# A change to a kernel

A Trainium2 kernel in Tile. Each change is traced through the code before it is run; then its result is given, and at the end why.

## The inputs

The reference program's inputs, by name, type and shape:

~~~text
x: float32 [128, 128, 128, 1]
L0_tok_w1: float32 [8, 8, 1, 64]
L0_tok_g1: float32 [64]
L0_tok_b1: float32 [64]
L0_tok_m1: float32 [64]
L0_tok_v1: float32 [64]
L0_tok_w2: float32 [4, 4, 64, 256]
L0_tok_g2: float32 [256]
L0_tok_b2: float32 [256]
L0_tok_m2: float32 [256]
L0_tok_v2: float32 [256]
L0_attn_Wq: float32 [256, 256]
L0_attn_Wk: float32 [256, 256]
L0_attn_Wv: float32 [256, 256]
L0_attn_w_mlp: float32 [32]
L0_attn_b_mlp: float32 [1]
L0_ffn_norm_w: float32 [256]
L0_ffn_router_w: float32 [4, 256]
L0_ffn_router_b: float32 [4]
L0_ffn_qkv_w: float32 [4, 192, 64]
L0_ffn_proj_w: float32 [4, 64, 64]
L0_ffn_proj_b: float32 [4, 64]
L0_ffn_out_w: float32 [256, 256]
L1_attn_Wq: float32 [256, 256]
L1_attn_bq: float32 [256]
L1_attn_Wk: float32 [256, 256]
L1_attn_bk: float32 [256]
L1_attn_Wv: float32 [256, 256]
L1_attn_bv: float32 [256]
L1_ffn_gate_w: float32 [256, 8]
L1_ffn_gate_b: float32 [8]
L1_ffn_w1: float32 [8, 256, 1024]
L1_ffn_b1: float32 [8, 1024]
L1_ffn_w2: float32 [8, 1024, 256]
L1_ffn_b2: float32 [8, 256]
~~~

## The kernel

This version passes the check below. Parts that the changes do not touch are left out, as marked.

~~~python
from contextlib import ExitStack
import numpy as np
import concourse.bass as bass
import concourse.tile as tile
from concourse import mybir
from concourse.bass_types import dram_disjoint_views
from concourse.masks import make_identity
from concourse._compat import with_exitstack
F32 = mybir.dt.float32
I32 = mybir.dt.int32
AF = mybir.ActivationFunctionType
ALU = mybir.AluOpType
AX = mybir.AxisListType
PSUM = bass.MemoryType.PSUM
DRAM = bass.MemoryType.DRAM
P = 128
B = 128
T = 64
D = 256
LN_EPS = 1e-5
BN_EPS = 1e-3
E, CAP, F = 8, 1280, 1024
class Ctx:
    def __init__(self, tc, const):
        nc = tc.nc
        self.tc, self.nc = tc, nc
        self.gf = const.tile([P, T], F32, name="gf")
        self.sidx = const.tile([P, T], I32, name="sidx")
        self.gidx = const.tile([P, T], I32, name="gidx")
        self.ident = const.tile([P, P], F32, name="ident")
        make_identity(nc, self.ident)
        self.nhalf = const.tile([P, T], F32, name="nhalf")
        nc.vector.memset(self.nhalf, -0.5)
    def buffers(self, big):
        self.x0 = big.tile([P, B * T], F32, name="x0")
        self.x1 = big.tile([P, B * T], F32, name="x1")
    def halves(self, order):
        return [x.rearrange("p (t b) -> p t b", b=B) for x in (self.x0, self.x1)]
def bcast(ap, axis, n):
    v = ap.unsqueeze(axis)
    shape = list(v.shape)
    shape[axis] = n
    return v.to_broadcast(shape)
def ln_stats(c, pool, src, n, tag):
    nc = c.nc
    mv = pool.tile([P, n, 2], F32, tag=f"mv{tag}", name=f"mv{tag}")
    rs = pool.tile([P, n], F32, tag=f"rs{tag}", name=f"rs{tag}")
    st = pool.tile([P, n, 6], F32, tag=f"st{tag}", name=f"st{tag}")
    for i in range(n):
        nc.vector.bn_stats(st[:, i, :], src[:, i, :])
    for i in range(n):
        nc.vector.bn_aggr(mv[:, i, :], st[:, i, :])
    nc.vector.tensor_scalar_add(rs, mv[:, :, 1], LN_EPS)
    nc.gpsimd.tensor_tensor(rs, rs, c.nhalf[:, :n], ALU.pow)
    return mv, rs
def ln_chunk(c, pool, src, n, dst, tag):
    mv, rs = ln_stats(c, pool, src, n, tag)
    for i in range(n):
        c.nc.vector.tensor_scalar(
            dst[:, i, :], src[:, i, :], mv[:, i, 0:1], rs[:, i : i + 1], ALU.subtract, ALU.mult
        )
def transpose_chunk(c, psum, xn, t0, n, order):
    nc = c.nc
    dst = c.halves(order)
    for fc in range(2):
        for i0 in range(0, n, 4):
            pt = psum.tile([P, 4, B], F32, tag="pt", name="pt")
            for i in range(4):
                nc.tensor.transpose(pt[:, i, :], xn[:, i0 + i, fc * P : (fc + 1) * P], c.ident)
            nc.scalar.copy(dst[fc][:, t0 + i0 : t0 + i0 + 4, :], pt)
def tokenizer(c, x, w1, bn1, w2, bn2):
    tc, nc, h2 = c.tc, c.nc, c.h2
    with (
        tc.tile_pool(name="tw", bufs=1) as wp,
        tc.tile_pool(name="tx", bufs=3) as xp,
        tc.tile_pool(name="ta", bufs=6) as ap_,
        tc.tile_pool(name="tp1", bufs=3, space=PSUM) as ps1,
        tc.tile_pool(name="tp2", bufs=4, space=PSUM) as ps2,
    ):
        w1bd = wp.tile([P, P], F32, name="w1bd")
        nc.gpsimd.memset(w1bd, 0.0)
        bnv1 = wp.tile([P, 4], F32, name="bnv1")
        bnv2 = wp.tile([P, 4, 4], F32, name="bnv2")
# ... lines 84 to 86 left out
        w2s = wp.tile([P, 8, D], F32, name="w2s")
# ... lines 88 to 91 left out
        def scale_offset(bnv, shape, name):
            s = wp.tile(shape, F32, name=f"s{name}")
            o = wp.tile(shape, F32, name=f"o{name}")
            nc.vector.tensor_scalar_add(s, bnv(3), BN_EPS)
            nc.gpsimd.tensor_tensor(s, s, c.nhalf[:, 0 : shape[1]], ALU.pow)
            nc.vector.tensor_mul(s, s, bnv(0))
            nc.vector.tensor_mul(o, bnv(2), s)
            nc.vector.tensor_sub(o, bnv(1), o)
            return s, o
        s1, o1 = scale_offset(lambda i: bnv1[:, i : i + 1], [P, 1], "1")
        s2, o2 = scale_offset(lambda i: bnv2[:, i, :], [P, 4], "2")
        inner, outer = {}, {}
        def conv1(ph):
            xt = xp.tile([P, 8, B], F32, tag="xt", name="xt")
            nc.sync.dma_start(xt, x[ph])
            a = ap_.tile([P, 8, B], F32, tag="a", name="a")
            d = ap_.tile([P, 8, B], F32, tag="d", name="d")
            for hf in range(2):
                pa = ps1.tile([P, 4, B], F32, tag="pa", name="pa")
                nc.tensor.matmul(pa, w1bd, xt[:, hf * 4 : hf * 4 + 4, :], start=True, stop=True)
                nc.scalar.activation(
                    a[:, hf * 4 : hf * 4 + 4, :], pa, AF.Identity, bias=o1, scale=s1
                )
            nc.gpsimd.memset(d[0:64, 0, :], 0.0)
            nc.gpsimd.memset(d[64:128, 7, :], 0.0)
            nc.vector.tensor_copy(d[0:64, 1:8, :], a[64:128, 0:7, :])
            nc.vector.tensor_copy(d[64:128, 0:7, :], a[0:64, 1:8, :])
            inner[ph], outer[ph] = a, d
        def conv2(oh):
            rows = [(kh, 2 * oh - 1 + kh) for kh in range(4) if 0 <= 2 * oh - 1 + kh < 16]
            taps = [(k * 4 + kh, src[ph]) for kh, ph in rows for k, src in ((0, inner), (1, outer))]
            for ab in range(4):
                pc = ps2.tile([P, 8, B // 2], F32, tag="pc", name="pc")
                for n, (k, src) in enumerate(taps):
                    for par in range(2):
                        r = slice(par * 64, par * 64 + 64)
                        nc.tensor.matmul(
                            pc[r],
                            w2s[:, k, ab * 64 : ab * 64 + 64],
                            src[:, :, r],
# ... lines 132 to 134 left out
                f = ab // 2 * 128 + oh * 16 + ab % 2 * 8
                o, i = h2[:, :, f : f + 8], pc.rearrange("p w n -> p n w")
                if ab % 2:
                    nc.vector.tensor_scalar(
                        o, i, s2[:, ab : ab + 1], o2[:, ab : ab + 1], ALU.mult, ALU.add
                    )
                else:
                    nc.scalar.activation(
                        o, i, AF.Identity, bias=o2[:, ab : ab + 1], scale=s2[:, ab : ab + 1]
                    )
        for ph in range(16):
            conv1(ph)
            if ph >= 2 and ph % 2 == 0:
                conv2(ph // 2 - 1)
        conv2(7)
def relu_attention(c, wqkv, wmlp, bmlp):
    tc, nc, h2 = c.tc, c.nc, c.h2
    NB = 16
    NP = NB // 2
    with (
        tc.tile_pool(name="aw", bufs=1) as wp,
        tc.tile_pool(name="an", bufs=2) as np_,
        tc.tile_pool(name="ab", bufs=2) as bp,
        tc.tile_pool(name="aat", bufs=1) as atp,
        tc.tile_pool(name="amv", bufs=3) as mvp,
        tc.tile_pool(name="amg", bufs=5) as mgp,
        tc.tile_pool(name="ae", bufs=3) as ep,
        tc.tile_pool(name="aps", bufs=2, space=PSUM) as pss,
        tc.tile_pool(name="apc", bufs=2, space=PSUM) as psc,
        tc.tile_pool(name="apq", bufs=3, space=PSUM) as psq,
        tc.tile_pool(name="apt", bufs=1, space=PSUM) as pst,
    ):
        w = wp.tile([P, 2, 3 * D], F32, name="w")
        nc.sync.dma_start(w, wqkv.rearrange("(c p) n -> p c n", p=P))
        wide = wp.tile([P, 2, 56], F32, name="wide")
        nc.gpsimd.memset(wide, 0.0)
        for g in range(8):
            nc.sync.dma_start(wide[g % 4 * 32 : g % 4 * 32 + 32, g // 4, 24 + g : 25 + g], wmlp)
        bm = wp.tile([P, 1], F32, name="bm")
        nc.sync.dma_start(bm, bmlp.partition_broadcast(P))
        def summed(dst, i, hf, part, start, stop):
            j, s = i % 4 * 32, 24 - i // 4 * 8
            nc.tensor.matmul(
                dst[j : j + 32], wide[:, hf, s : s + 32], part, start=start, stop=stop
            )
        def direct(i, hf):
            return i // 4 == 2 or (i // 4 == 3 and (hf == 0 or i % 4 == 2))
        def prepare(b0, blk):
            p0 = b0 // 2
            blk.xT = xT = bp.tile([P, 2, NP, P], F32, tag="xT", name="xT")
            blk.k = k = bp.tile([P, 2, NB, T], F32, tag="k", name="k")
            blk.v = v = bp.tile([P, NP, D], F32, tag="v", name="v")
            mv, rs = ln_stats(c, np_, h2[:, p0 : p0 + NP, :], NP, "a")
            nb = np_.tile([P, NP], F32, tag="nb", name="nb")
            nc.vector.scalar_tensor_tensor(nb, mv[:, :, 0], -1.0, rs, ALU.mult, ALU.mult)
            yield
            for n0 in range(0, NP, 2):
                xn = np_.tile([P, 2, D], F32, tag="xn", name="xn")
# ... lines 193 to 197 left out
                pt = psq.tile([P, 2, 2, P], F32, tag="pq", name="pt")
                for fc in range(2):
                    for n in range(2):
                        nc.tensor.transpose(pt[:, fc, n], xn[:, n, fc * P : fc * P + P], c.ident)
                nc.scalar.copy(xT[:, :, n0 : n0 + 2], pt)
                if n0 == 2:
                    yield
            yield
            for s in range(0, NP, 4):
                for fo in range(2):
                    pq = psq.tile([P, 8, T], F32, tag="pq", name="pk")
                    for fi in range(2):
                        nc.tensor.matmul(
                            pq.rearrange("p i t -> p (i t)"),
                            w[:, fi, D + fo * P : D + (fo + 1) * P],
                            xT[:, fi, s : s + 4, :].rearrange("p n t -> p (n t)"),
                            start=(fi == 0),
                            stop=(fi == 1),
                        )
                    nc.scalar.copy(k[:, fo, 2 * s : 2 * s + 8], pq)
                yield
            for i in range(0, NP, 2):
                pv = psq.tile([P, 2, D], F32, tag="pq", name="pv")
                for j in range(2):
                    for fi in range(2):
# ... lines 223 to 228 left out
                        )
                nc.scalar.copy(v[:, i : i + 2], pv)
                if i == 2:
                    yield
            pk = psq.tile([P, T], F32, tag="pq", name="pkb")
            for i0 in range(0, NB, 4):
                for hf in range(2):
                    for i in range(i0, i0 + 4):
                        js = [(n, f) for n in range(i % 4, NB, 4) for f in range(2)]
                        js = [(n, f) for n, f in js if not direct(n // 2 * 2, f)]
                        if (i, hf) in js:
                            summed(pk, i, hf, k[:, hf, i], (i, hf) == js[0], (i, hf) == js[-1])
            blk.kb = kb = bp.tile([P, T], F32, tag="kb", name="kb")
            nc.vector.tensor_scalar(kb, pk, -1.0, bm, ALU.mult, ALU.add)
            yield
        def scores(blk, q0):
            pq = psc.tile([P, 2, NB, 8], F32, tag="pc", name="pc")
            xi = blk.xT.rearrange("p c n (b t) -> p c (n b) t", b=2)
            for fo in range(2):
                for fi in range(2):
                    nc.tensor.matmul(
                        pq[:, fo],
                        w[:, fi, fo * P : (fo + 1) * P],
                        xi[:, fi, :, q0 : q0 + 8],
                        start=(fi == 0),
                        stop=(fi == 1),
                    )
            q = ep.tile([P, 2, NB // 2, 8], F32, tag="q", name="q")
            nc.scalar.copy(q, pq[:, :, NB // 2 :])
            blk.sc[q0] = sc = pss.tile([P, 8, T], F32, tag="sc", name="sc")
            nc.tensor.matmul(sc, c.ident, bcast(blk.kb, 1, 8), start=True, stop=False)
            def larger(pool, i, n, hf):
                m = pool.tile([P, n, 8, T], F32, tag="m", name="m")
                nc.vector.tensor_tensor(
                    m, bcast(pq[:, hf, i : i + n], 3, T), bcast(blk.k[:, hf, i : i + n], 2, 8), ALU.max
                )
                return m
            def difference(i, hf):
                m = mgp.tile([P, 2, 8, T], F32, tag="m", name="m")
                s = i - NB // 2
                nc.gpsimd.tensor_tensor(
                    m, bcast(q[:, hf, s : s + 2], 3, T), bcast(blk.k[:, hf, i : i + 2], 2, 8), ALU.subtract
                )
                nc.scalar.activation(m, m, AF.Relu)
                return m
            for n, (i0, hf) in enumerate(((0, 0), (8, 0), (0, 1), (4, 0), (8, 1), (4, 1), (12, 0), (12, 1))):
                if not direct(i0, hf) and not direct(i0 + 2, hf):
                    m = larger(mvp, i0, 4, hf)
                    parts = [m[:, j] for j in range(4)]
                else:
                    ms = [
                        difference(i, hf) if direct(i, hf) else larger(mgp, i, 2, hf)
                        for i in (i0, i0 + 2)
                    ]
                    parts = [m[:, j] for m in ms for j in range(2)]
                for j in range(4):
                    summed(sc, i0 + j, hf, parts[j], False, n == 7)
                yield
        def tail(blk, q0):
            sc = blk.sc.pop(q0)
            e = ep.tile([P, 8, T], F32, tag="e", name="e")
            mx = ep.tile([P, 8], F32, tag="mx", name="mx")
            nc.vector.tensor_reduce(mx, sc, AX.X, ALU.max)
            nc.vector.tensor_scalar_max(mx, mx, 0.0)
            nc.vector.scalar_tensor_tensor(e, sc, 0.0, bcast(mx, 2, T), ALU.max, ALU.subtract)
            nc.scalar.activation(e, e, AF.Exp)
            yield
            nc.vector.tensor_reduce(mx, e, AX.X, ALU.add)
            nc.vector.reciprocal(mx, mx)
            nc.gpsimd.tensor_mul(e, e, bcast(mx, 2, T))
            yield
            pt = pst.tile([P, 8, 64], F32, tag="pt", name="pt")
            rows = c.ident.rearrange("p (a b r) -> p b a r", b=2, r=32)
            for j in range(8):
                for par in range(2):
                    nc.tensor.matmul(
                        pt[par * 64 : par * 64 + 64, j], e[:, j], rows[:, par], start=True, stop=True
                    )
            if q0 == 0:
                blk.at = atp.tile([P, T, 64], F32, tag="at", name="at")
            nc.scalar.copy(blk.at[:, q0 : q0 + 8], pt)
            yield
        def finish(b0, blk):
            p0 = b0 // 2
            for hf in range(2):
                oT = np_.tile([P, NP, 2, T], F32, tag="oT", name="oT", bufs=1)
                po = [psq.tile([P, NP, T], F32, tag="pq", name="po") for _ in range(2)]
                for n in range(NP):
                    for g in range(4):
                        for par in range(2):
                            r = slice(par * 64, par * 64 + 64)
                            f = (hf * 4 + g) * 32
                            nc.tensor.matmul(
                                po[par][g * 32 : g * 32 + 32, n],
                                blk.v[r, n, f : f + 32],
                                blk.at[r, :, n % 2 * 32 + n // 2 * 8 + hf * 4 + g],
                                start=True,
                                stop=True,
                            )
                for par in range(2):
                    nc.scalar.copy(oT[:, :, par], po[par])
                for n0 in range(0, NP, 4):
                    pt = psq.tile([P, 4, P], F32, tag="pq", name="pto")
                    for n in range(4):
                        nc.tensor.transpose(
                            pt[:, n], oT[:, n0 + n].rearrange("p b t -> p (b t)"), c.ident
                        )
                    hv = h2[:, p0 + n0 : p0 + n0 + 4].rearrange("p n (d g) -> p n g d", g=8)
                    hv = hv[:, :, hf * 4 : hf * 4 + 4]
                    nc.vector.tensor_add(hv, hv, pt.rearrange("p n (g d) -> p n g d", d=32))
                yield
        class Block:
            def __init__(self):
                self.sc = {}
        def run(steps):
            for _ in steps:
                pass
        blocks = {0: Block()}
        run(prepare(0, blocks[0]))
        after, ending = iter(()), iter(())
        for b0 in range(0, B, NB):
            blk = blocks[b0]
            nxt = iter(())
            if b0 + NB < B:
                blocks[b0 + NB] = Block()
                nxt = prepare(b0 + NB, blocks[b0 + NB])
            for q0 in range(0, T, 8):
                for n, _ in enumerate(scores(blk, q0)):
                    if n in (1, 3, 5):
                        next(after, None)
                    if n in (6, 7):
                        next(ending, None)
                    if n == 6 and q0 > 0:
                        next(nxt, None)
                run(after)
                after = tail(blk, q0)
                if q0 == 0:
                    run(ending)
            run(nxt)
            ending = finish(b0, blk)
        run(after)
        run(ending)
def expert_attention(c, hd, normw, wr, br, wqkv, wproj, bproj, wout):
    tc, nc, h2 = c.tc, c.nc, c.h2
    SCALE = float(1.0 / np.sqrt(np.float32(32)))
    NP = B // 2
    with tc.tile_pool(name="fw", bufs=1) as wp:
        nw = wp.tile([P, 2], F32, name="nw")
        nc.sync.dma_start(nw, normw)
        wrs = wp.tile([P, 2, 4], F32, name="wrs")
        nc.sync.dma_start(wrs, wr.rearrange("(c p) e -> p c e", p=P))
        brs = wp.tile([P, 4], F32, name="brs")
        nc.sync.dma_start(brs, br.partition_broadcast(P))
        w = wp.tile([P, 3 * D], F32, name="w")
        for k in range(2):
            nc.sync.dma_start(w[k * 64 : k * 64 + 64, :], wqkv)
        wp_s = wp.tile([P, 2, 64], F32, name="wp_s")
        nc.scalar.dma_start(wp_s, wproj.rearrange("(c p) o -> p c o", p=P))
        bp = wp.tile([P, 64], F32, name="bp")
        nc.gpsimd.memset(bp, 0.0)
        nc.scalar.dma_start(bp[0:4, :], bproj)
        wo = wp.tile([P, 2, D], F32, name="wo")
        nc.scalar.dma_start(wo, wout.rearrange("(c p) n -> p c n", p=P))
        with (
            tc.tile_pool(name="fv", bufs=1) as vp,
            tc.tile_pool(name="fq", bufs=2) as qp,
            tc.tile_pool(name="fe", bufs=3) as ep,
            tc.tile_pool(name="fn", bufs=2) as np_,
            tc.tile_pool(name="fb", bufs=2) as bp_,
            tc.tile_pool(name="fps", bufs=4, space=PSUM) as pss,
            tc.tile_pool(name="fpy", bufs=2, space=PSUM) as psy,
            tc.tile_pool(name="fpq", bufs=2, space=PSUM) as psq,
        ):
            vbs, gTs = [], []
            for k in range(2):
                vb = vp.tile([P, 2, 4, 4, 2, 33], F32, name=f"vb{k}")
                nc.gpsimd.memset(vb, 0.0)
                for eh in range(2):
                    nc.gpsimd.memset(vb[eh * 64 : eh * 64 + 64, :, :, :, eh, 32:33], 1.0)
                vbs.append(vb)
                gT = vp.tile([P, P], F32, name=f"gT{k}")
                nc.gpsimd.memset(gT, 0.0)
                gTs.append(gT)
            NB = 8
            def prepare(p0):
                xT = bp_.tile([P, 2, NB, P], F32, tag="xT", name="xT")
                gate = bp_.tile([P, NB, 4], F32, tag="gate", name="gate")
                hc = h2[:, p0 : p0 + NB, :]
                x = np_.tile([P, NB, D], F32, tag="x", name="x")
                ln_chunk(c, np_, hc, NB, x, "a")
                nc.gpsimd.tensor_add(hc, hc, x)
                ln_chunk(c, np_, x, NB, x, "b")
                for n0 in range(0, NB, 4):
                    for fc in range(2):
                        pt = psq.tile([P, 4, P], F32, tag="pq", name="ptx")
                        for n in range(4):
                            nc.tensor.transpose(pt[:, n], x[:, n0 + n, fc * P : fc * P + P], c.ident)
                        nc.scalar.activation(
                            xT[:, fc, n0 : n0 + 4], pt, AF.Copy, scale=nw[:, fc : fc + 1]
                        )
                pg = psy.tile([P, NB, 4], F32, tag="py", name="pg")
                for n in range(NB):
                    for fc in range(2):
                        nc.tensor.matmul(
                            pg[:, n, :], xT[:, fc, n], wrs[:, fc, :], start=(fc == 0), stop=(fc == 1)
                        )
                gm = np_.tile([P, NB], F32, tag="gm", name="gm")
                nc.vector.tensor_add(gate, pg, bcast(brs, 1, NB))
                nc.vector.tensor_reduce(gm, gate, AX.X, ALU.max)
                nc.vector.tensor_sub(gate, gate, bcast(gm, 2, 4))
                nc.scalar.activation(gate, gate, AF.Exp)
                nc.vector.tensor_reduce(gm, gate, AX.X, ALU.add)
                nc.vector.reciprocal(gm, gm)
                nc.vector.tensor_mul(gate, gate, bcast(gm, 2, 4))
                return xT, gate
            blocks = {0: prepare(0)}
            for p in range(NP):
                vb, gT = vbs[p % 2], gTs[p % 2]
                if p % NB == 4 and p + 4 < NP:
                    blocks[p + 4] = prepare(p + 4)
                xT, gate = blocks[p // NB * NB]
                pn = p % NB
                qk = qp.tile([P, 4, 2, 2, P], F32, tag="qk", name="qk")
                for cq in range(4):
                    r = slice(cq % 2 * 64, cq % 2 * 64 + 64)
                    pq = psq.tile([P, 2, 2, P], F32, tag="pq", name="pq")
                    for k in range(2):
                        for eh in range(2):
                            nc.tensor.matmul(
                                pq[:, k, eh, :],
                                w[r, k * D + eh * P : k * D + eh * P + P],
                                xT[r, cq // 2, pn],
                                start=True,
                                stop=True,
                            )
                    nc.scalar.copy(qk[:, cq], pq)
                for par in range(2):
                    r = slice(par * 64, par * 64 + 64)
                    pv = psq.tile([P, 2, 2, P], F32, tag="pq", name="pv")
                    for j in range(2):
                        for cc in range(2):
                            for eh in range(2):
                                nc.tensor.matmul(
                                    pv[eh * 64 : eh * 64 + 64, j, cc, :],
                                    xT[r, cc, pn, j * 64 : j * 64 + 64],
                                    w[r, 2 * D + eh * P : 2 * D + eh * P + P],
                                    start=True,
                                    stop=True,
                                )
                    for j in range(2):
                        for eh in range(2):
                            e_ = slice(eh * 64, eh * 64 + 64)
                            nc.any.tensor_copy(
                                vb[e_, j, par::2, :, eh, 0:32],
                                pv[e_, j].rearrange("p c (r d) -> p c r d", d=32),
                            )
                scs = [pss.tile([P, 4, 2, T], F32, tag="sc", name="sc") for _ in range(4)]
                for cq in range(4):
                    for eh in range(2):
                        for j in range(2):
                            for r in range(4):
                                rr = slice(r * 32, r * 32 + 32)
                                nc.tensor.matmul(
                                    scs[r][j * 64 : j * 64 + 64, cq, eh, :],
                                    qk[rr, cq, 0, eh, j * 64 : j * 64 + 64],
                                    qk[rr, cq, 1, eh, j * 64 : j * 64 + 64],
                                    start=True,
                                    stop=True,
                                )
                y = ep.tile([P, 4, 2, 4, 32], F32, tag="y", name="y", bufs=2)
                for r in range(4):
                    sc = scs[r]
                    e = ep.tile([P, 8, T], F32, tag="e", name="e")
                    mx = ep.tile([P, 8], F32, tag="mx", name="mx")
                    scv = sc.rearrange("p c e s -> p (c e) s")
                    nc.vector.tensor_reduce(mx, scv, AX.X, ALU.max)
                    nc.vector.tensor_sub(e, scv, bcast(mx, 2, T))
                    nc.scalar.activation(e, e, AF.Exp, scale=SCALE)
                    pt = psq.tile([P, 4, P], F32, tag="pq", name="pt")
                    for cq in range(4):
                        nc.tensor.transpose(
                            pt[:, cq, :],
                            e[:, 2 * cq : 2 * cq + 2, :].rearrange("p e s -> p (e s)"),
                            c.ident,
                        )
                    et = ep.tile([P, 4, P], F32, tag="et", name="et")
                    nc.scalar.copy(et, pt)
                    py = psy.tile([P, 4, 2, 33], F32, tag="py", name="py")
                    for cq in range(4):
                        for j in range(2):
                            nc.tensor.matmul(
                                py[j * 64 : j * 64 + 64, cq].rearrange("p e d -> p (e d)"),
                                et[:, cq, j * 64 : j * 64 + 64],
                                vb[:, j, cq, r].rearrange("p e d -> p (e d)"),
                                start=True,
                                stop=True,
                            )
                    f = ep.tile([P, 4, 2], F32, tag="f", name="f")
                    nc.vector.reciprocal(f, py[:, :, :, 32])
                    nc.vector.tensor_mul(f, f, bcast(gate[:, pn, r // 2 :: 2], 1, 4))
                    nc.vector.tensor_mul(y[:, :, :, r, :], py[:, :, :, 0:32], bcast(f, 3, 32))
                pgt = psy.tile([4, P], F32, tag="py", name="pgt")
                nc.tensor.transpose(pgt, gate[:, pn, :], c.ident)
                nc.any.tensor_copy(gT[0:4, :], pgt)
                yT = ep.tile([P, 4, 2, P], F32, tag="yT", name="yT", bufs=2)
                for c0 in range(0, 4, 2):
                    pt = psq.tile([P, 2, 2, P], F32, tag="pq", name="pty")
                    for cq in range(2):
                        for eh in range(2):
                            nc.tensor.transpose(
                                pt[:, cq, eh, :],
                                y[:, c0 + cq, eh].rearrange("p r d -> p (r d)"),
                                c.ident,
                            )
                    nc.any.tensor_copy(yT[:, c0 : c0 + 2], pt)
                po = psy.tile([P, 2, P], F32, tag="py", name="po")
                for cq in range(4):
                    o = po[cq % 2 * 64 : cq % 2 * 64 + 64, cq // 2, :]
                    for eh in range(2):
                        nc.tensor.matmul(o, wp_s[:, eh, :], yT[:, cq, eh, :], start=(eh == 0), stop=False)
                    nc.tensor.matmul(o, bp, gT, start=False, stop=True)
                oT = ep.tile([P, 2, P], F32, tag="oT", name="oT", bufs=2)
                nc.any.tensor_copy(oT, po)
                pw = psy.tile([P, D], F32, tag="py", name="pw")
# ... lines 553 to 560 left out
def linear_attention(c, hd, wqkv, bqkv):
    tc, nc, h = c.tc, c.nc, c.h
    with (
        tc.tile_pool(name="ln", bufs=2) as np_,
        tc.tile_pool(name="lnp", bufs=4, space=PSUM) as npp,
    ):
        for t0 in range(0, T, 8):
            (nc.sync if t0 % 16 else nc.scalar).dma_start(h[:, t0 : t0 + 8, :], hd[:, t0 : t0 + 8, :])
            xn = np_.tile([P, 8, D], F32, tag="xn", name="xn")
# ... lines 570 to 572 left out
    with (
        tc.tile_pool(name="lw", bufs=1) as wp,
        tc.tile_pool(name="ls", bufs=1) as sp,
        tc.tile_pool(name="lpq", bufs=2, space=PSUM) as psq,
        tc.tile_pool(name="lpv", bufs=2, space=PSUM) as psv,
        tc.tile_pool(name="lps", bufs=1, space=PSUM) as pss,
        tc.tile_pool(name="lpo", bufs=2, space=PSUM) as pso,
    ):
        w = wp.tile([P, 2, 3 * D], F32, name="w")
        nc.sync.dma_start(w, wqkv.rearrange("(c p) n -> p c n", p=P))
        bs = wp.tile([P, 3 * D], F32, name="bs")
        nc.scalar.dma_start(bs, bqkv.partition_broadcast(P))
        ones = wp.tile([P, P], F32, name="ones")
        nc.gpsimd.memset(ones, 1.0)
        am = wp.tile([P, P], F32, name="am")
        nc.gpsimd.memset(am, 0.0)
        for hp in range(4):
            q = wp.tile([P, 16, D], F32, tag="q", name="q")
            k = wp.tile([P, 16, D], F32, tag="k", name="k")
            v = wp.tile([P, 16, D], F32, tag="v", name="v")
            for i in range(0, 16, 2):
                pv = psv.tile([P, 2, D], F32, tag="pv", name="pv")
                for j in range(2):
                    t = hp * 16 + i + j
                    pq = psq.tile([P, 2 * D], F32, tag="pq", name="pq")
# ... lines 598 to 613 left out
            st = sp.tile([P, P], F32, tag="st", name="st")
            mc = sp.tile([P, 1], F32, tag="mc", name="mc")
            dg = sp.tile([P, P], F32, tag="dg", name="dg")
            nc.vector.tensor_reduce(st, q3, AX.X, ALU.max)
            pm = pss.tile([P, P], F32, tag="pm", name="pm")
# ... lines 619 to 621 left out
            pb = pss.tile([P, P], F32, tag="pm", name="pb")
# ... lines 623 to 626 left out
            pr = pss.tile([P, P], F32, tag="pm", name="pr")
            nc.tensor.matmul(pr, ones, st, start=True, stop=True)
            rq = sp.tile([P, P], F32, tag="rq", name="rq")
# ... lines 630 to 633 left out
            ks = sp.tile([P, 2, 32], F32, tag="ks", name="ks")
# ... lines 635 to 646 left out
            pa = pss.tile([P, P], F32, tag="pa", name="pa")
# ... lines 648 to 652 left out
            vT = sp.tile([P, 32, B], F32, tag="vT", name="vT")
            for d0 in range(0, 32, 4):
                pt = psq.tile([P, 4, B], F32, tag="pq", name="pt")
# ... lines 656 to 658 left out
            for d0 in range(0, 32, 4):
                po = pso.tile([P, 4, 2, T], F32, tag="po", name="po")
# ... lines 661 to 666 left out
def zero_rows(c, zp, buf):
    nc = c.nc
    z = zp.tile([P, 512], F32, name="z")
    nc.gpsimd.memset(z, 0.0)
    zr = buf[0 : E * CAP, :].rearrange("(p n r) f -> p n (r f)", p=P, r=2)
    for n in range(0, 40, 4):
        nc.sync.dma_start(zr[:, n : n + 4, :], bcast(z, 1, 4))
def route(c, buf, wg, bg):
    tc, nc, h = c.tc, c.nc, c.h
    gf, sidx, gidx = c.gf, c.sidx, c.gidx
    with tc.tile_pool(name="mr", bufs=1) as rp:
        bgs = rp.tile([P, E], F32, name="bgs")
        nc.sync.dma_start(bgs, bg.partition_broadcast(P))
        wgs = rp.tile([P, 2, E], F32, name="wgs")
        nc.sync.dma_start(wgs, wg.rearrange("(c p) e -> p c e", p=P))
        xn = [x.rearrange("p (t f) -> p t f", f=D) for x in (c.x0, c.x1)]
        with (
            tc.tile_pool(name="mn", bufs=2) as np_,
            tc.tile_pool(name="mg", bufs=1) as gp,
            tc.tile_pool(name="mnp", bufs=3, space=PSUM) as npp,
            tc.tile_pool(name="mgp", bufs=1, space=PSUM) as gpp,
        ):
            pl = gpp.tile([P, T, E], F32, name="pl")
            for t0 in range(0, T, 8):
                xc = xn[t0 // 32][:, t0 % 32 : t0 % 32 + 8, :]
                ln_chunk(c, np_, h[:, t0 : t0 + 8, :], 8, xc, "a")
                for i in range(0, 8, 2):
                    pt = npp.tile([P, 2, 2, B], F32, tag="pt", name="pt")
# ... lines 695 to 699 left out
                    xt = np_.tile([P, 2, 2, B], F32, tag="xt", name="xt")
# ... lines 701 to 710 left out
            def g8(name):
                return gp.tile([P, T, E], F32, name=name)
            def g1(name):
                return gp.tile([P, T], F32, name=name)
# ... lines 715 to 736 left out
            before = gp.tile([P, P], F32, name="before")
# ... lines 738 to 741 left out
            pp = gpp.tile([P, E], F32, name="pp")
# ... lines 743 to 768 left out
def experts(c, buf, ybuf, w1, b1, w2, b2):
    tc, nc = c.tc, c.nc
    NT = 5
    with (
        tc.tile_pool(name="ew", bufs=2) as wp,
        tc.tile_pool(name="ex", bufs=2) as xp,
        tc.tile_pool(name="ept", bufs=2, space=PSUM) as pst,
        tc.tile_pool(name="eph", bufs=2, space=PSUM) as psh,
        tc.tile_pool(name="epo", bufs=2, space=PSUM) as pso,
    ):
        for e in range(E):
            w1s = wp.tile([P, 2, F], F32, tag="w1", name="w1s")
            nc.sync.dma_start(w1s, w1[e].rearrange("(c p) f -> p c f", p=P))
            w2s = wp.tile([P, 8, D], F32, tag="w2", name="w2s")
            nc.scalar.dma_start(w2s, w2[e].rearrange("(c p) f -> p c f", p=P))
            b1s = wp.tile([P, 8], F32, tag="b1", name="b1s")
            nc.sync.dma_start(b1s, b1[e])
            b2s = wp.tile([P, D], F32, tag="b2", name="b2s")
            nc.scalar.dma_start(b2s, b2[e].partition_broadcast(P))
            for hf in range(2):
                r0 = e * CAP + hf * NT * P
                xr = xp.tile([P, NT, D], F32, tag="xr", name="xr")
# ... lines 791 to 793 left out
                xt = xp.tile([P, 2, NT, P], F32, tag="xt", name="xt")
                for n in range(NT):
                    pt = pst.tile([P, 2, P], F32, tag="pt", name="pt")
# ... lines 797 to 799 left out
                hT = xp.tile([P, 8, 2, NT * 64], F32, tag="hT", name="hT")
                for f in range(8):
                    ph = psh.tile([P, 2, 512], F32, tag="ph", name="ph")
# ... lines 803 to 816 left out
                yr = xp.tile([P, NT, D], F32, tag="yr", name="yr")
                for n in range(NT):
                    po = pso.tile([P, D], F32, tag="po", name="po")
# ... lines 820 to 831 left out
def collect(c, ybuf, out):
    tc, nc, h = c.tc, c.nc, c.h
    gf, gidx = c.gf, c.gidx
    NG = 8
    with tc.tile_pool(name="o", bufs=3) as op:
        for t0 in range(0, T, NG):
            y = op.tile([P, NG, D], F32, tag="y", name="y")
# ... lines 839 to 849 left out
            nf = op.tile([P, NG, D], I32, tag="nf", name="nf")
            a = op.tile([P, NG, D], F32, tag="a", name="a")
            b = op.tile([P, NG, D], F32, tag="b", name="b")
# ... lines 853 to 860 left out
def vit_tower(ctx: ExitStack, tc: tile.TileContext, a, out):
    const = ctx.enter_context(tc.tile_pool(name="const", bufs=1))
    dram = ctx.enter_context(tc.tile_pool(name="dram", bufs=1, space=DRAM))
    c = Ctx(tc, const)
    buf = dram.tile([E * CAP + B * T, D], F32, name="buf")
    ybuf = dram.tile([E * CAP, D], F32, name="ybuf")
    hd = dram.tile([B, T, D], F32, name="hd")
    with tc.tile_pool(name="stream", bufs=1) as sp:
        c.h2 = sp.tile([P, B // 2, D], F32, name="h2")
        tokenizer(c, a["x"], a["w1"], a["bn1"], a["w2"], a["bn2"])
        relu_attention(c, a["wqkv0"], a["wmlp"], a["bmlp"])
        with tc.tile_pool(name="z", bufs=1) as zp:
# ... lines 873 to 876 left out
    with tc.tile_pool(name="h", bufs=1) as hp:
        c.h = hp.tile([P, T, D], F32, name="h")
        with tc.tile_pool(name="big", bufs=1) as big:
# ... lines 880 to 912 left out
def kernel(**inputs):
# ... lines 914 to 917 left out
    aps = {
        k: nc.dram_tensor(f"in_{k}", v.shape, mybir.dt.from_np(v.dtype), kind="ExternalInput").ap()
        for k, v in arrays.items()
    }
    out = nc.dram_tensor("out", (B, T, D), F32, kind="ExternalOutput").ap()
# ... lines 923 to 927 left out
~~~

## The check

Each version is built for the chip and then run in the instruction-level simulator with its race detector on. The run must end, and the outputs must be finite and agree with the reference within bounds. A version can fail by a data race, a semaphore race, a deadlock, NaN or inf, wrong values, a read of memory that it has not written, or a refusal by the build. The simulator fills memory that was never written with NaN and refuses most reads of bytes that still belong to an earlier tile. Tile gives a tile its slot at its first write; tiles of one tag take their slots in the order in which the code first writes them, while other ready work may be reordered; a deadlock over slots is found when the kernel is built.

## Change 1, to the kernel above

~~~diff
--- before.py
+++ after.py
@@ -241,8 +241,9 @@
             blk.kb = kb = bp.tile([P, T], F32, tag="kb", name="kb")
             nc.vector.tensor_scalar(kb, pk, -1.0, bm, ALU.mult, ALU.add)
             yield
-        def scores(blk, q0):
-            pq = psc.tile([P, 2, NB, 8], F32, tag="pc", name="pc")
+        def queries(blk, q0):
+            blk.pq[q0] = pc = psc.tile([P, 2 * NB * 8 + 8], F32, tag="pc", name="pc")
+            pq = pc[:, : 2 * NB * 8].rearrange("p (c i t) -> p c i t", c=2, i=NB)
             xi = blk.xT.rearrange("p c n (b t) -> p c (n b) t", b=2)
             for fo in range(2):
                 for fi in range(2):
@@ -253,61 +254,60 @@
                         start=(fi == 0),
                         stop=(fi == 1),
                     )
-            q = ep.tile([P, 2, NB // 2, 8], F32, tag="q", name="q")
+            blk.q[q0] = q = ep.tile([P, 2, NB // 2, 8], F32, tag="q", name="q")
             nc.scalar.copy(q, pq[:, :, NB // 2 :])
-            blk.sc[q0] = sc = pss.tile([P, 8, T], F32, tag="sc", name="sc")
-            nc.tensor.matmul(sc, c.ident, bcast(blk.kb, 1, 8), start=True, stop=False)
-            def larger(pool, i, n, hf):
+        class Chunk:
+            def __init__(self, blk, q0):
+                self.blk, self.q0, self.parts = blk, q0, {}
+                self.pc = blk.pq.pop(q0)
+                self.pq = self.pc[:, : 2 * NB * 8].rearrange("p (c i t) -> p c i t", c=2, i=NB)
+                self.q = blk.q.pop(q0)
+                self.sc = pss.tile([P, 8, T], F32, tag="sc", name="sc")
+                nc.tensor.matmul(self.sc, c.ident, bcast(blk.kb, 1, 8), start=True, stop=False)
+            def larger(self, pool, i, n, hf):
                 m = pool.tile([P, n, 8, T], F32, tag="m", name="m")
-                nc.vector.tensor_tensor(
-                    m, bcast(pq[:, hf, i : i + n], 3, T), bcast(blk.k[:, hf, i : i + n], 2, 8), ALU.max
-                )
-                return m
-            def difference(i, hf):
+                k = bcast(self.blk.k[:, hf, i : i + n], 2, 8)
+                nc.vector.tensor_tensor(m, bcast(self.pq[:, hf, i : i + n], 3, T), k, ALU.max)
+                for j in range(n):
+                    self.parts[i + j, hf] = m[:, j]
+            def difference(self, i, hf):
                 m = mgp.tile([P, 2, 8, T], F32, tag="m", name="m")
                 s = i - NB // 2
-                nc.gpsimd.tensor_tensor(
-                    m, bcast(q[:, hf, s : s + 2], 3, T), bcast(blk.k[:, hf, i : i + 2], 2, 8), ALU.subtract
+                k = bcast(self.blk.k[:, hf, i : i + 2], 2, 8)
+                nc.gpsimd.tensor_tensor(m, bcast(self.q[:, hf, s : s + 2], 3, T), k, ALU.subtract)
+                nc.scalar.activation(m, m, AF.Relu)
+                for j in range(2):
+                    self.parts[i + j, hf] = m[:, j]
+            def add(self, i0, hf, last=False):
+                for i in range(i0, i0 + 4):
+                    summed(self.sc, i, hf, self.parts[i, hf], False, last)
+            def exponents(self):
+                self.e = e = ep.tile([P, 8, T], F32, tag="e", name="e")
+                self.mx = mx = ep.tile([P, 8], F32, tag="mx", name="mx")
+                pm = self.pc[:, 2 * NB * 8 :]
+                nc.vector.tensor_reduce(pm, self.sc, AX.X, ALU.max)
+                nc.vector.tensor_scalar_max(mx, pm, 0.0)
+                nc.vector.scalar_tensor_tensor(
+                    e, self.sc, 0.0, bcast(mx, 2, T), ALU.max, ALU.subtract
                 )
-                nc.scalar.activation(m, m, AF.Relu)
-                return m
-            for n, (i0, hf) in enumerate(((0, 0), (8, 0), (0, 1), (4, 0), (8, 1), (4, 1), (12, 0), (12, 1))):
-                if not direct(i0, hf) and not direct(i0 + 2, hf):
-                    m = larger(mvp, i0, 4, hf)
-                    parts = [m[:, j] for j in range(4)]
-                else:
-                    ms = [
-                        difference(i, hf) if direct(i, hf) else larger(mgp, i, 2, hf)
-                        for i in (i0, i0 + 2)
-                    ]
-                    parts = [m[:, j] for m in ms for j in range(2)]
-                for j in range(4):
-                    summed(sc, i0 + j, hf, parts[j], False, n == 7)
-                yield
-        def tail(blk, q0):
-            sc = blk.sc.pop(q0)
-            e = ep.tile([P, 8, T], F32, tag="e", name="e")
-            mx = ep.tile([P, 8], F32, tag="mx", name="mx")
-            nc.vector.tensor_reduce(mx, sc, AX.X, ALU.max)
-            nc.vector.tensor_scalar_max(mx, mx, 0.0)
-            nc.vector.scalar_tensor_tensor(e, sc, 0.0, bcast(mx, 2, T), ALU.max, ALU.subtract)
-            nc.scalar.activation(e, e, AF.Exp)
-            yield
-            nc.vector.tensor_reduce(mx, e, AX.X, ALU.add)
-            nc.vector.reciprocal(mx, mx)
-            nc.gpsimd.tensor_mul(e, e, bcast(mx, 2, T))
-            yield
-            pt = pst.tile([P, 8, 64], F32, tag="pt", name="pt")
-            rows = c.ident.rearrange("p (a b r) -> p b a r", b=2, r=32)
-            for j in range(8):
-                for par in range(2):
-                    nc.tensor.matmul(
-                        pt[par * 64 : par * 64 + 64, j], e[:, j], rows[:, par], start=True, stop=True
-                    )
-            if q0 == 0:
-                blk.at = atp.tile([P, T, 64], F32, tag="at", name="at")
-            nc.scalar.copy(blk.at[:, q0 : q0 + 8], pt)
-            yield
+                nc.scalar.activation(e, e, AF.Exp)
+            def sums(self):
+                nc.vector.tensor_reduce(self.mx, self.e, AX.X, ALU.add)
+                nc.vector.reciprocal(self.mx, self.mx)
+            def weights(self):
+                nc.gpsimd.tensor_mul(self.e, self.e, bcast(self.mx, 2, T))
+            def transposed(self):
+                blk, q0 = self.blk, self.q0
+                pt = pst.tile([P, 8, 64], F32, tag="pt", name="pt")
+                rows = c.ident.rearrange("p (a b r) -> p b a r", b=2, r=32)
+                for j in range(8):
+                    for par in range(2):
+                        nc.tensor.matmul(
+                            pt[par * 64 : par * 64 + 64, j], self.e[:, j], rows[:, par], start=True, stop=True
+                        )
+                if q0 == 0:
+                    blk.at = atp.tile([P, 64, T], F32, tag="at", name="at")
+                nc.scalar.copy(blk.at[:, :, q0 : q0 + 8], pt.rearrange("p q c -> p c q"))
         def finish(b0, blk):
             p0 = b0 // 2
             for hf in range(2):
@@ -321,12 +321,13 @@
                             nc.tensor.matmul(
                                 po[par][g * 32 : g * 32 + 32, n],
                                 blk.v[r, n, f : f + 32],
-                                blk.at[r, :, n % 2 * 32 + n // 2 * 8 + hf * 4 + g],
+                                blk.at[r, n % 2 * 32 + n // 2 * 8 + hf * 4 + g, :],
                                 start=True,
                                 stop=True,
                             )
                 for par in range(2):
                     nc.scalar.copy(oT[:, :, par], po[par])
+                yield
                 for n0 in range(0, NP, 4):
                     pt = psq.tile([P, 4, P], F32, tag="pq", name="pto")
                     for n in range(4):
@@ -336,38 +337,73 @@
                     hv = h2[:, p0 + n0 : p0 + n0 + 4].rearrange("p n (d g) -> p n g d", g=8)
                     hv = hv[:, :, hf * 4 : hf * 4 + 4]
                     nc.vector.tensor_add(hv, hv, pt.rearrange("p n (g d) -> p n g d", d=32))
-                yield
+                if hf == 0:
+                    yield
         class Block:
             def __init__(self):
-                self.sc = {}
+                self.pq, self.q = {}, {}
         def run(steps):
             for _ in steps:
                 pass
+        chunks = [(b0, q0) for b0 in range(0, B, NB) for q0 in range(0, T, 8)]
         blocks = {0: Block()}
         run(prepare(0, blocks[0]))
-        after, ending = iter(()), iter(())
-        for b0 in range(0, B, NB):
-            blk = blocks[b0]
-            nxt = iter(())
-            if b0 + NB < B:
-                blocks[b0 + NB] = Block()
-                nxt = prepare(b0 + NB, blocks[b0 + NB])
-            for q0 in range(0, T, 8):
-                for n, _ in enumerate(scores(blk, q0)):
-                    if n in (1, 3, 5):
-                        next(after, None)
-                    if n in (6, 7):
-                        next(ending, None)
-                    if n == 6 and q0 > 0:
-                        next(nxt, None)
-                run(after)
-                after = tail(blk, q0)
-                if q0 == 0:
-                    run(ending)
-            run(nxt)
-            ending = finish(b0, blk)
-        run(after)
-        run(ending)
+        with tc.manual_schedule():
+            queries(blocks[0], 0)
+            before, others = None, []
+            for n, (b0, q0) in enumerate(chunks):
+                blk = blocks[b0]
+                if q0 == 8 and b0 + NB < B:
+                    blocks[b0 + NB] = Block()
+                    others.append(prepare(b0 + NB, blocks[b0 + NB]))
+                def other():
+                    if others and next(others[0], others) is others:
+                        others.pop(0)
+                ch = Chunk(blk, q0)
+                ch.difference(8, 0)
+                ch.larger(mvp, 0, 4, 0)
+                ch.add(0, 0)
+                if before:
+                    before.exponents()
+                ch.difference(10, 0)
+                ch.add(8, 0)
+                ch.larger(mvp, 4, 4, 0)
+                ch.add(4, 0)
+                if n + 1 < len(chunks):
+                    b1, q1 = chunks[n + 1]
+                    if b1 != b0:
+                        while others:
+                            other()
+                    queries(blocks[b1], q1)
+                ch.difference(8, 1)
+                if before:
+                    before.sums()
+                other()
+                ch.difference(10, 1)
+                ch.larger(mvp, 0, 4, 1)
+                ch.add(8, 1)
+                ch.add(0, 1)
+                if before:
+                    before.weights()
+                ch.difference(12, 0)
+                if before:
+                    before.transposed()
+                    if q0 == 0:
+                        others.append(finish(chunks[n - 1][0], before.blk))
+                ch.larger(mvp, 4, 4, 1)
+                ch.add(4, 1)
+                ch.difference(14, 0)
+                ch.larger(mgp, 12, 2, 1)
+                ch.add(12, 0)
+                ch.difference(14, 1)
+                other()
+                ch.add(12, 1, True)
+                before = ch
+            before.exponents()
+            before.sums()
+            before.weights()
+            before.transposed()
+            run(finish(b0, blk))
 def expert_attention(c, hd, normw, wr, br, wqkv, wproj, bproj, wout):
     tc, nc, h2 = c.tc, c.nc, c.h2
     SCALE = float(1.0 / np.sqrt(np.float32(32)))
~~~

### Trace

1. The diff, hunk by hunk:
 - `scores` becomes `queries`. The `psc` tile, tag "pc", grows to `[P, 2 * NB * 8 + 8]`, and `blk.pq` and `blk.q` carry handles forward.
 - `Chunk` holds `sc` (`pss`), and `larger`, `difference` and `add` use `mvp`, `mgp` and `self.parts`.
 - `exponents` puts the row maximum in PSUM columns 256..263 of the pc tile.
 - `sums`, `weights` and `transposed` replace `tail`. `blk.at` turns from `[P, T, 64]` into `[P, 64, T]`, still in `atp`, `bufs=1`.
 - `finish` reads `at` with swapped indices, gains a yield after the `oT` copies, and drops its last yield.
 - The driver becomes one flat loop under `tc.manual_schedule()`, with a FIFO list `others`.

2. PSUM size and operands of the pc tile. 2*16*8+8 = 264 fp32 are 1056 bytes, which fit one 2 KiB bank. Banks: `pss` 2, `psc` 2, `psq` 3 and `pst` 1 make 8, as before. `tensor_reduce(pm, self.sc, ...)` has one PSUM input and a 4-byte PSUM output. The Trainium skill allows VectorE 4-byte PSUM writes and one PSUM tensor input. `tensor_scalar_max(mx, pm, 0.0)` reads pm after that write. Could the query matmuls' `start=True` damage pm? They precede it on this tile, and the skill says the flag clears bits over the bank, not data. Columns 256..263 are written before they are read, so nothing uninitialised is met here.

3. Rotation of pc, sc and q. In chunk n, `before.exponents()` ends the use of pc and sc of n-1. Only then does `queries` for n+1 write a third pc, into the slot of n-1. Sc of n+1 is first written in the next chunk's constructor. Q has three slots for two live chunks. These three rotate in code order.

4. Coverage of the sums. `direct` is true for 8..11, for 12..15 with hf 0, and for 14 and 15 through i=14 with hf 1. The loop calls `difference` on (8,0), (10,0), (8,1), (10,1), (12,0), (14,0), (14,1), and `larger` on (0,0), (4,0), (0,1), (4,1) and the pair (12,1). Every key of `parts` is written before its `add`: (12,0) needs differences 12 and 14, both placed above it. Eight adds cover all groups, and `last=True` comes with (12,1), as the former n == 7. The kb sum uses the same `direct`, so the values match.

5. Slots of `mgp`, five. Tiles d1,d2 are freed by `add(8, 0)`, d3,d4 by `add(8, 1)`, d5,d6 by `add(12, 0)`, d7,d8 by `add(12, 1)`. D6 needs d1, d7 needs d2, d8 needs d3: each freed above. The next chunk's d1 needs d4 and its d2 needs d5, also freed above. `mvp` has three slots, and four tiles are each consumed at most one `add` later. No blockage here.

6. New layout of `at`. `pt` is `[P, 8, 64]`, and `pt.rearrange("p q c -> p c q")` is `[P, 64, 8]`, matching `blk.at[:, :, q0 : q0 + 8]`. The reader takes `blk.at[r, col, :]`, the same column formula and T values. Shapes and meaning agree.

7. Generators across yields. In `prepare`, every `psq` tile visible is copied before a yield (some lines there are left out). In `finish`, both `po` tiles are copied to `oT` before the new yield; `oT`, `bufs=1`, lives across it and is rewritten only in the hf=1 step. `prepare` needs 8 calls at most, with seven yields.

8. How many calls does `finish` get before the next block writes its `at`? `finish` now has four steps: (1) hf=0 matmuls and copies, (2) hf=0 transposes and additions, (3) hf=1 matmuls and copies, (4) hf=1 transposes and additions. Take block 16, chunk n=8, q0=0. Its first `other()` finds `others` empty, because `prepare` was drained. `before.transposed()` is for chunk (0,56), then `others.append(finish(...))` follows. The second `other()` runs step 1. Chunk n=9, q0=8: `prepare` is appended behind `finish`; the first `other()` runs step 2.

9. Continuing in chunk n=9: next in code comes `before.transposed()`, where `before` is chunk (16, 0). Its `self.q0 == 0`, so `blk.at = atp.tile(...)` makes a new tile and `nc.scalar.copy(blk.at[:, :, q0 : q0 + 8], pt...)` is its first write. `atp` has one slot, still held by block 0's `at`. Step 3, which reads `blk.at[r, ...]` of block 0 for hf=1, is only traced by the second `other()` of this chunk, below that copy. Before the change, `if q0 == 0: run(ending)` finished those reads within the first chunk, so the old order closed this; that line is removed.

10. Can the late reads run anyway? The ScalarE copy needs block 0's `at` released, which needs step 3's matmuls. On ScalarE, behind the copy, stands the `Relu` of `difference(14, 0)`. On TensorE, ahead of step 3, stand the matmuls of `add(12, 0)`, which read that Relu's output. With the order written, as `manual_schedule` indicates, ScalarE waits for TensorE's step 3, and TensorE waits at `add(12, 0)` for ScalarE. The skill's PSUM page has ScalarE strictly FIFO and matmuls starting in program order, so neither passes the other. The cycle does not depend on timing, and it is met at the first block boundary. Only a scheduler free to lift step 3 above the copy would escape it.

11. Remaining places. At the block change, `while others: other()` makes sure that `prepare` is drained before `queries(blocks[b1], q1)`, so xT and kb exist. For the two slots of xT, k and v, `prepare` of block 32 is called from chunk q0=16 on, after `finish` of block 0 ended in its first `other()`. So v of block 0 is free by then. The final `run(finish(b0, blk))` follows the last `transposed` and is in order.

12. Weighing. Values, banks and operands hold, but the single `at` slot is asked for at q0=8 while half of the previous block's `finish` still has to read the old tile. Under the written order this is a slot cycle, found when the kernel is built. The forecast is a deadlock; the doubt left is how strictly `manual_schedule` keeps code order.

Verdict before the run: it deadlocks (chance of passing: 6 in 100).

### Result

The version deadlocked.

~~~text
DeadlockException: Deadlock detected!
Tile at_2216 (needed by I-2217, InstTensorCopy from kernel.py::310) is waiting for a slot of tag 'at' (without tag= or offset=, a tile's tag is its name) of pool 'aat' (bufs=1); all of that tag's slots are held by at_1245.
Tile m_2346 (needed by I-2347, InstTensorTensor from kernel.py::277) is waiting for a slot of tag 'm' (without tag= or offset=, a tile's tag is its name) of pool 'amg' (bufs=5); all of that tag's slots are held by m_2224, m_2227, m_2233, m_2311, m_2326.
If the tiles on a line above must be live at the same time, raise bufs= for their tag or give some of them another tag.
  line 959, in kernel: with tile.TileContext(nc) as tc:
~~~

## Trying a fix

Steps 8 to 10 found it: at_2216 is block 16's `at`, at_1245 block 0's. m_2346 waits downstream, behind the Relu of `difference(14, 0)`. Step 3 of `finish` can be placed before that `transposed`; `bufs=2` would cost 16 KiB on a nearly full SBUF.

~~~diff
--- before.py
+++ after.py
@@ -388,4 +388,6 @@
                 ch.difference(12, 0)
                 if before:
+                    if q0 == 8 and b0:
+                        other()
                     before.transposed()
                     if q0 == 0:
~~~

In chunk q0=8 of each later block, the first call runs step 2 of `finish`, the added call step 3, and only then is `at` rewritten; the last call runs step 4. `prepare` still starts afterwards, so v is free. Step 3 takes two of three `psq` slots, whose earlier readers are already in the code. No space is added. What remains is a race or wrong value that the deadlock hid. Chance of passing: 87 in 100.

The patched version passed the check.

The run confirms that step 3 of `finish`, traced ahead of `transposed`, breaks the slot cycle, with no second fault in the check; the patched version was not run on a chip. The patch cures the fault. It gives up the placement of step 3 near the end of the q0=8 chunk. A second `other()` at the end of the q0=0 chunk is another place by the code, untested.

## Why change 1 failed

The deciding rule is that a tag with one slot gives it to a new tile only when the old tile's last use is done; the message states it as one slot, still held. The wait became a deadlock because the old tile's last reads stood on TensorE behind `add(12, 0)`, which needed a Relu queued on ScalarE behind the waiting copy. That the written order is kept is inferred from `manual_schedule` and agrees with both runs.

In the kernel before change 1, the two `next(ending, None)` calls at `n in (6, 7)` of the q0=0 chunk gave the protection: they traced both halves of `finish` before the next `tail` wrote `at`.

On a chip. The build stops while the instructions are being ordered, so no program exists and nothing reaches a chip.

The trace in hindsight. Two remarks are false, without effect on the verdict. Step 9 says that `if q0 == 0: run(ending)` finished the old reads, but the two `next(ending, None)` calls at n = 6 and 7 had already traced both halves of the old `finish`, and `run(ending)` only exhausted the generator. Step 10 says that only lifting step 3 above the copy would escape the cycle, but lifting the Relu of `difference(14, 0)` above the copy on ScalarE would break it too. Step 9 decided the verdict, and step 10 supplied the cycle.

The recounts hold: 264 columns are 1056 bytes, banks total 8, eight adds, seven yields in `prepare`, and four steps in `finish`. Step 5's rotation holds too: the next chunk's third `mgp` tile needs d6, which the cycle keeps alive, so the second line of the message follows from the first.

Step 10 leaned on a guess about `manual_schedule`; the deadlock settles that neither step 3 of `finish` nor that Relu was lifted above the copy. Step 7 rested partly on left-out lines of `prepare`. The trace named no second fault, and the patched version showed none in the check.

To carry over. When work is cut into generator steps interleaved by hand, count which call makes the last read of each tile, and compare it with the first write that takes over its slot; with `bufs=1` that is the next tile of the tag. A last read traced before that write is safe from this cycle. One traced after it deadlocks when it depends, through the order kept on the engines, on work queued behind that write.
